# A change to a kernel

A Trainium2 kernel in raw Bass. Each change is traced through the code before it is run; then its result is given, and at the end why.

## The inputs

From the reference program:

~~~python
kernel_name = 'mk_cond_resid_d2_seqx_r4_dc1de0'
~~~

The reference program's inputs, by name, type and shape:

~~~text
x: float32 [16, 256, 256]
cond_64: float32 [16, 64]
mask_BxS_bf1: bool [16, 256]
L0_cond_g_norm: float32 [256]
L0_cond_Wq: float32 [256, 1024]
L0_cond_Wkv: float32 [256, 128]
L0_cond_q_scale: float32 [64]
L0_cond_k_scale: float32 [64]
L0_cond_null_attn_bias: float32 [16]
L0_cond_w0: float32 [1, 256]
L0_cond_b0: float32 [256]
L0_cond_g0: float32 [256]
L0_cond_w1: float32 [256, 256]
L0_cond_b1: float32 [256]
L0_cond_g1: float32 [256]
L0_cond_w2: float32 [256, 16]
L0_cond_b2: float32 [16]
L0_cond_Wout: float32 [1024, 256]
L0_cond_g_out: float32 [256]
L1_cond_wt: float32 [8, 256]
L1_cond_wg: float32 [8, 64]
L1_cond_w_gate: float32 [8, 256, 128]
L1_cond_w_up: float32 [8, 256, 128]
L1_cond_w_down: float32 [8, 128, 256]
L1_cond_sw_gate: float32 [256, 256]
L1_cond_sw_up: float32 [256, 256]
L1_cond_sw_down: float32 [256, 256]
~~~

## The kernel

This version passes the check below. Parts that the changes do not touch are left out, as marked.

~~~python
from contextlib import ExitStack
import numpy as np
import concourse.bass as bass
from concourse import mybir
ALU = mybir.AluOpType
ACT = mybir.ActivationFunctionType
AX = mybir.AxisListType.X
F32 = mybir.dt.float32
BF16 = mybir.dt.bfloat16
F32R = mybir.dt.float32r
U8 = mybir.dt.uint8
U32 = mybir.dt.uint32
I32 = mybir.dt.int32
P = 128
B, N, D = 16, 256, 256
HEADS, DH = 16, 64
PAIRS = HEADS // 2
KC = D // P
E, SHARED = 8, 2
BLOCKS = E + SHARED
COND = 64
NULL_ROWS = 64
TOK = 512
TILES = TOK // P
BB = TOK // N
ROUNDS = B * N // TOK
GROUPS = 4
STEPS = 4
ALL = GROUPS * STEPS
GH = 2 * STEPS
KVN = 2 * DH + HEADS
LN_EPS = 1e-5
# ... lines 33 to 41 stand in the diff
    te.matmul(dst, a_lo, b_hi, start=False, stop=False)
    return te.matmul(dst, a_hi, b_lo, start=False, stop=stop)
class Events:
    def __init__(self, sem, per, base=0):
        self.sem, self.per, self.base = sem, per, base
    def at(self, r, c):
        return r * self.per + (c + self.base)
def need(eng, ev, r, c):
    value = ev.at(r, c)
    if isinstance(value, int) and value <= ev.base:
        return
    eng.wait_ge(ev.sem, value)
def stand(eng, waited):
    eng.sem_inc(waited, 1)
class Chain:
    def __init__(self, ev):
        self.ev, self.r, self.c = ev, 0, 0
    def start(self, r):
        self.r, self.c = r, 0
    def link(self, eng, ins):
        self.c += 1
        assert self.c <= self.ev.per
        ins.then_inc(self.ev.sem, 1)
# ... lines 65 to 73 stand in the diff
    out_t = out.rearrange("(r t p) d -> r p t d", t=TILES, p=P)
    with ExitStack() as ctx:
        def sb(name, shape, dt=F32):
            return ctx.enter_context(nc.sbuf_tensor(name, shape, dt))
        def ps(name, shape):
            return ctx.enter_context(nc.psum_tensor(name, shape, F32))
        def events(name, per, base=0):
# ... lines 81 to 88 stand in the diff
        null_bias = sb("null_bias", [P, HEADS])
        Unull = sb("Unull", [P, D])
# ... lines 91 to 93 left out
        ident = sb("ident", [P, P])
# ... lines 95 to 99 left out
        xnT = [sb(f"xnT_{part}", [P, KC, TOK], F32R) for part in ("hi", "lo")]
# ... lines 101 to 105 left out
        T_SIZE = 2 * GH * (N + 1 + P + 1)
        work = sb("work", [P, T_SIZE])
# ... lines 108 to 114 stand in the diff
              for i in range(2)]
        T0 = [work[:, 2 * GH * (N + 1) + i * GH * (P + 1):2 * GH * (N + 1) + (i + 1) * GH * (P + 1)]
# ... lines 117 to 131 left out
        kss = sb("kss", [P, TILES])
        rk = sb("rk", [P, TILES])
# ... lines 134 to 144 stand in the diff
        lgx = sb("lgx", [P, TILES])
        lgc = sb("lgc", [P, TILES, E])
# ... lines 147 to 153 left out
        oh1 = sb("oh1", [P, TILES, E])
        oh2 = sb("oh2", [P, TILES, E])
# ... lines 156 to 173 stand in the diff
        pst = misc[:, 8:20].rearrange("p (t s) -> p t s", t=2)
        pmv = misc[:, 20:24].rearrange("p (t s) -> p t s", t=2)
# ... lines 176 to 190 left out
        Wq_in = qs[:, 0:KC, :]
        wprod = qs[:, KC:2 * KC, :].rearrange("p c (h d) -> p (c h) d", h=HEADS)
        Wkvn_in = work[:, 4096:4096 + KC * KVN].rearrange("p (c k) -> p c k", c=KC)
        psS = ps("psS", [P, 2, 512])
# ... lines 195 to 202 stand in the diff
        pre_v = events("pre_v", 0)
        pre_p = events("pre_p", 0)
# ... lines 205 to 216 stand in the diff
        mk_done = events("mk_done", 1)
        kss_done = events("kss_done", 1)
# ... lines 219 to 226 left out
        pt0_done = events("pt0_done", GROUPS * STEPS)
        pn_done = events("pn_done", GROUPS)
# ... lines 229 to 235 stand in the diff
        ysum = events("ysum", TILES, 1)
        vchain = {n: Chain(events("v_" + n, k)) for n, k in
# ... lines 238 to 241 left out
        sq_done = events("sq_done", TILES)
# ... lines 243 to 246 left out
        x1T_a = events("x1T_a", 1)
        lex_done = events("lex_done", 1)
        wT_done = events("wT_done", 1)
# ... lines 250 to 255 left out
        hw_done = events("hw_done", E, 1)
# ... lines 257 to 267 left out
        x1T_ps = events("x1T_ps", 2)
# ... lines 269 to 275 stand in the diff
        PRE_SMALL = 16 * 12
# ... lines 277 to 280 left out
        def _(sp):
            sp.sem_inc(wscr_in.sem, wscr_in.base)
            sp.sem_inc(out_in.sem, out_in.base)
            sp.dma_start(rows_b, rows[0:5, :].rearrange("n d -> (n d)").rearrange("(a m) -> a m", a=1)
                         .to_broadcast([P, 5 * D])).then_inc(ld_small.sem, 16)
            sp.dma_start(gout[:], rows[5:6, :].to_broadcast([P, D])).then_inc(ld_small.sem, 16)
            sp.dma_start(smalls_b[:, 0:224], smalls.to_broadcast([P, 224])).then_inc(ld_small.sem, 16)
            sp.dma_start(w1s, w1).then_inc(ld_small.sem, 16)
            sp.dma_start(w2s, w2).then_inc(ld_small.sem, 16)
            sp.dma_start(vnull[0:DH, :], condR[1:2, :].rearrange("a d -> d a")).then_inc(ld_small.sem, 16)
            sp.dma_start(vnull[DH:P, :], condR[1:2, :].rearrange("a d -> d a")).then_inc(ld_small.sem, 16)
            sp.dma_start(gn, gnorm).then_inc(ld_small.sem, 16)
            sp.dma_start(condTs, condT).then_inc(ld_small.sem, 16)
            sp.dma_start(wgTs, wgT).then_inc(ld_small.sem, 16)
            sp.dma_start(Wt[:], wt).then_inc(ld_small.sem, 16)
            sp.dma_start(Wkvn_in[:, :, 0:2 * DH], wkv).then_inc(ld_small.sem, 16)
            def load_norm_x(r):
                need(sp, xn_done, r - 1, TILES)
                stand(sp, waited_sp)
                sp.dma_start(xin[:], x_t[r]).then_inc(xin_in.sem, 16)
            def load_round(r):
                need(sp, mk_done, r - 1, 1)
                stand(sp, waited_sp)
                sp.dma_start(mask8[:], mask[:, bass.ds(r * TOK, TOK)]).then_inc(mask_in.sem, 16)
# ... lines 305 to 311 stand in the diff
                stand(sp, waited_sp)
                sp.dma_start(wscr.ap(), WT[:]).then_inc(wscr_in.sem, 16)
                sp.wait_ge(wscr_in.sem, wscr_in.at(m, 16))
                for e in range(E):
                    if e >= WB_RING:
                        need(sp, hw_done, m, e - WB_RING + 1)
# ... lines 318 to 330 stand in the diff
            sp.wait_ge(pre_d.sem, 16)
            sp.dma_start(bscr2.ap().rearrange("p h j -> h p j"),
                         bass.AP(tensor=bscr, offset=P - 1, ap=[[2 * N, HEADS], [-1, P], [1, N]])) \
# ... lines 334 to 348 stand in the diff
        @block.gpsimd
        def _(pool):
            pool.sem_inc(hw_done.sem, hw_done.base)
            pool.memset(ident[:], 0.0).then_inc(pre_p.sem, 1)
            pool.memset(neghalf[:], -0.5).then_inc(pre_p.sem, 1)
            pool.iota(posi[:], pattern=[[-P, 2]], base=N - 1, channel_multiplier=-1).then_inc(pre_p.sem, 1)
            pool.iota(iota8i[:], pattern=[[1, E]], base=0, channel_multiplier=0).then_inc(pre_p.sem, 1)
# ... lines 356 to 360 left out
            pool.tensor_tensor(nrs, nss, neghalf[:, 0:1], ALU.pow).then_inc(pre_p.sem, 1)
# ... lines 362 to 367 stand in the diff
            def attention(r, moe, following):
                need(pool, kss_done, r, 1)
                pool.tensor_tensor(rk[:], kss[:], neghalf[:, 0:TILES], ALU.pow).then_inc(rk_done.sem, 1)
# ... lines 371 to 391 stand in the diff
                    norm_x(following)
            def weigh(m, k):
# ... lines 394 to 400 stand in the diff
            with pool.Fori(1, ROUNDS - 1) as r:
# ... lines 402 to 406 left out
        def _(act):
            for k, v in enumerate((V_SILU0, V_SILU1)):
                act.wait_ge(pre_v.sem, v)
                act.activation(pe, ph, ACT.Exp, scale=-1.0).then_inc(pre_a.sem, 1)
            def attention(r, moe):
                need(act, xnT_ps, r, 1)
                act.activation(xnT[0][:, 0, :], psT[:, 0, :], ACT.Copy).then_inc(xnT_a.sem, 1)
# ... lines 414 to 422 left out
                for t in range(TILES):
                    if t == 1:
                        need(act, kdT_ps, r, 1)
                        act.activation(KB[0:DH, :, 0, :], psO[0:DH, :].rearrange("p (b j) -> p b j", b=BB),
# ... lines 427 to 441 stand in the diff
                    need(act, qT_ps, r, 2 * t + 1)
# ... lines 443 to 455 stand in the diff
                sl = g % 2
# ... lines 457 to 466 left out
            def turned(r, n):
                need(act, pt1_ps, r, n + 1)
                need(act, pv_ps, r, n - 1)
                act.activation(PT[n % 2][:, :, P:3 * P], psT[:, 0, :].rearrange("p (h c) -> p h c", h=2),
# ... lines 471 to 484 stand in the diff
                act.activation(leaky[k % 2][:], psG[:], ACT.Relu, scale=(1 - LEAKY) / LEAKY) \
                    .then_inc(relu_done.sem, 1)
# ... lines 487 to 495 left out
        def _(dve):
            for ev in (leaky_done, h_done, ysum):
                dve.sem_inc(ev.sem, ev.base)
            count = [0]
            def pre(ins):
                count[0] += 1
                ins.then_inc(pre_v.sem, 1)
                dve.wait_ge(pre_v.sem, count[0])
                return count[0]
# ... lines 505 to 564 left out
            n = pre(dve.tensor_copy(relbuf[:, 0:N], psO[0:HEADS, 0:N]))
# ... lines 566 to 572 stand in the diff
                                      None, ALU.mult))
            pre(dve.tensor_tensor(wprod, Wq_in.rearrange("p c (h d) -> p (c h) d", h=HEADS),
                                  knull.unsqueeze(1).to_broadcast([P, KC * HEADS, DH]), ALU.mult))
            pre(dve.tensor_reduce(wnull, wprod, AX, ALU.add))
            pre(dve.tensor_copy(Wkvn_in[:, :, 2 * DH:], wnull.rearrange("p (c h) -> p c h", c=KC)))
            for src, cols in ((Wkvn_in, slice(0, KVN)), (Wq_in, slice(KVN, KVN + HEADS * DH))):
# ... lines 579 to 585 stand in the diff
                ch = vchain["ln1"]
# ... lines 587 to 591 left out
                stand(dve, waited)
# ... lines 593 to 596 left out
                dve.tensor_scalar(ve[:], mv[:, :, 1], LN_EPS, None, ALU.add).then_inc(ln_var.sem, 1)
            def norm_x(r):
                need(dve, rstd_done, r, 1)
                for t in range(TILES):
                    dve.tensor_scalar(xn[:, t, :], xin[:, t, :], mv[:, t, 0:1], rstd[:, t:t + 1],
                                      ALU.subtract, ALU.mult).then_inc(xn_done.sem, 1)
            def attention(r, moe, following):
                need(dve, xnT_ps, r, 2)
                dve.tensor_copy(xnT[0][:, 1, :], psT[:, 1, :]).then_inc(xnT_v.sem, 1)
                for c, ev in ((0, xnT_a), (1, xnT_v)):
                    need(dve, ev, r, 1)
                    dve.tensor_tensor(xnT[1][:, c, :], psT[:, c, :], xnT[0][:, c, :].bitcast(F32),
                                      ALU.subtract).then_inc(xnT_v.sem, 1)
# ... lines 610 to 617 stand in the diff
                ch.link(dve, dve.tensor_tensor(ksq[:], kvs[:, :, 0:DH], kvs[:, :, 0:DH], ALU.mult))
# ... lines 619 to 624 left out
                for i in range(2):
                    ins = dve.tensor_tensor(kd[:, :, i, :], kn[:], qk_scale[:].unsqueeze(1)
# ... lines 627 to 630 left out
                for t in range(TILES):
                    if t == 1:
# ... lines 633 to 640 stand in the diff
                    if t >= 1:
# ... lines 642 to 646 left out
                ch.link(dve, dve.tensor_tensor(null_s[:], null_s[:], null_bias[:].unsqueeze(1)
# ... lines 648 to 668 stand in the diff
                        turned(r, n - LAG)
# ... lines 670 to 679 left out
                stand(dve, waited)
# ... lines 681 to 684 left out
                dve.tensor_scalar(ve2[:], mv2[:, :, 1], LN_EPS, None, ALU.add).then_inc(y_var.sem, 1)
# ... lines 686 to 755 left out
            def router(m):
                ch = vchain["router"]
                ch.start(m)
# ... lines 759 to 765 stand in the diff
                dve.tensor_tensor(lgc[:], lg[:], lgx[:].unsqueeze(2).to_broadcast([P, TILES, E]),
                                  ALU.subtract).then_inc(lg_done.sem, 1)
# ... lines 768 to 772 left out
                stand(dve, waited)
# ... lines 774 to 776 left out
                stand(dve, waited)
# ... lines 778 to 790 left out
                ch.link(dve, dve.tensor_tensor(wsel[:], oh1[:], score[:], ALU.mult))
# ... lines 792 to 808 stand in the diff
            with dve.Fori(1, ROUNDS - 1) as r:
# ... lines 810 to 825 stand in the diff
                .then_inc(pre_t.sem, 1)
            for layer in range(2):
                te.wait_ge(pre_v.sem, (V_ACT0, V_ACT1)[layer])
                for t in range(2):
                    for c in range(KC):
                        mm = te.transpose(psS[:, layer, c * N + t * P:c * N + (t + 1) * P],
                                          ph[:, t, c * P:(c + 1) * P], ident[:])
                mm.then_inc(pre_t.sem, 1)
                te.wait_ge(pre_v.sem, (V_HT0, V_HT1)[layer])
                w, n = ((w1s, D), (w2s, HEADS))[layer]
                for t in range(2):
                    for c in range(KC):
                        mm = te.matmul(psT[:, layer, t * n:(t + 1) * n], phT[:, c, t * P:(t + 1) * P],
                                       w[:, c, :], start=(c == 0), stop=(c == KC - 1))
                mm.then_inc(pre_t.sem, 1)
            te.wait_ge(pre_v.sem, V_REL)
# ... lines 842 to 850 stand in the diff
            def attention(r, moe):
                need(te, xn_done, r, TILES)
                for c in range(KC):
                    for t in range(TILES):
                        mm = te.transpose(psT[:, c, t * P:(t + 1) * P], xn[:, t, c * P:(c + 1) * P], ident[:])
                    mm.then_inc(xnT_ps.sem, 1)
# ... lines 857 to 860 left out
                for t in range(TILES):
                    for c in range(KC):
                        mm = products(te, psT[:, t // 2, (t % 2) * 2 * P:(t % 2 + 1) * 2 * P],
                                      [part[:, c, t * P:(t + 1) * P] for part in xnT],
                                      [part[:, c, 0:2 * P] for part in Wqkv], c == 0, c == KC - 1)
                    if t % 2 == 1:
                        mm.then_inc(kv_ps.sem, 1)
# ... lines 868 to 870 left out
                for t in range(TILES):
                    if t == 1:
                        need(te, kvs_done, r, 2)
                        need(te, kd_done, r, 1)
                        for tt in range(TILES):
                            mm = te.transpose(psO[:, tt * P:(tt + 1) * P],
                                              kd[:, tt, :, :].rearrange("p a d -> p (a d)"), ident[:])
                        mm.then_inc(kdT_ps.sem, 1)
                    if t == 3 and moe is not None:
                        turn_weights(moe)
                    if t >= 2:
# ... lines 882 to 896 stand in the diff
                    need(te, qn_done, r, t + 1)
                    if n >= 4:
                        need(te, qT_a if half == 0 else qT_v, r, t - 1)
                    for q in range(4):
# ... lines 901 to 908 stand in the diff
                need(te, kb_v, r, 1)
                need(te, mk_done, r, 1)
# ... lines 911 to 918 stand in the diff
                        value(r, n - LAG - 1)
# ... lines 920 to 923 left out
                for t in range(TILES):
                    dst = psS[:, t // 2, (t % 2) * D:(t % 2 + 1) * D]
                    for p in range(PAIRS):
# ... lines 927 to 934 stand in the diff
                q0 = bb * N
# ... lines 936 to 944 left out
            def turn(r, n):
# ... lines 946 to 949 left out
                for i in range(2):
                    for j in range(2):
                        mm = te.transpose(psT[:, 0, (2 * i + j) * P:(2 * i + j + 1) * P],
                                          T1[sl][:, 2 * s + i, j * P:(j + 1) * P], ident[:])
                mm.then_inc(pt1_ps.sem, 1)
# ... lines 955 to 957 left out
                for i in range(2):
                    mm = te.transpose(psT[:, 1, i * P:(i + 1) * P], T0[sl][:, 2 * s + i, 0:P], ident[:])
                if s == STEPS - 1:
                    te.transpose(psT[0:GH, 1, 2 * P:3 * P], T0[sl][:, :, P], ident[:])
                    mm = te.transpose(psT[0:GH, 1, 3 * P:4 * P], T1[sl][:, :, N], ident[:])
                mm.then_inc(pt0_ps.sem, 1)
            def value(r, n):
# ... lines 965 to 971 left out
                for i in range(2):
                    mm = te.matmul(psO[i * DH:(i + 1) * DH, P:N], kvs[:, 2 * bb + 1, DH:2 * DH],
                                   PT[n % 2][:, i, N:N + P], start=False, stop=True)
                mm.then_inc(pv_ps.sem, 1)
# ... lines 976 to 1020 stand in the diff
            m = ROUNDS - 1
            turn_x1(m)
# ... lines 1023 to 1030 stand in the diff
    a = {k: np.asarray(v) for k, v in a.items()}
    def chunks(w):
# ... lines 1033 to 1039 stand in the diff
        "condT": cond.T,
        "condR": cond,
        "mask": a["mask_BxS_bf1"].reshape(1, B * N).view(np.uint8),
# ... lines 1043 to 1050 stand in the diff
        "gnorm": a["L0_cond_g_norm"].reshape(KC, P).T,
        "rows": np.stack([a["L0_cond_w0"][0], a["L0_cond_b0"], a["L0_cond_g0"], a["L0_cond_b1"],
# ... lines 1053 to 1068 left out
~~~

## The check

Each version is built for the chip and then run in the instruction-level simulator with its race detector on. The run must end, and the outputs must be finite and agree with the reference within bounds. A version can fail by a data race, a semaphore race, a deadlock, NaN or inf, wrong values, a read of memory that it has not written, or a refusal by the build. The simulator fills memory that was never written with NaN and refuses most reads of bytes that still belong to an earlier tile.

## Change 1, to the kernel above

~~~diff
--- before.py
+++ after.py
@@ -33,9 +33,13 @@
 BIG = 1e30
 LEAKY = 0.01
 ORDER = list(range(E, BLOCKS)) + list(range(E))
-WB_RING = 4
+WB_RING = 2
+H_RING = 3
+W_RING = 3
 LAG = 4
-AT_STEP = {0: 6, 2: 7, 16: 8, 18: 9}
+GATE_AT = {0: 5, 3: 6, 6: 7, 9: 8, 12: 9}
+UP_AT = {1: 5, 4: 6, 7: 7, 10: 8, 13: 9}
+DOWN_AT = {0: 2, 3: 3, 6: 4, 9: 5, 12: 6, 15: 7, 17: 8, 19: 9}
 def products(te, dst, a, b, start, stop):
     (a_hi, a_lo), (b_hi, b_lo) = a, b
     te.matmul(dst, a_hi, b_hi, start=start, stop=False)
@@ -65,9 +69,10 @@
         eng.wait_ge(self.ev.sem, self.ev.at(self.r, self.c))
     def end(self):
         assert self.c == self.ev.per, (self.c, self.ev.per)
-def attention_moe(nc, x, condT, condR, mask, wq, wkv, wout, wgate, wup, wdown, wt, wgT, gnorm,
+def attention_moe(nc, x, condT, condR, mask, wq, wkv, wout, wgu, wdown, wt, wgT, gnorm,
                   rows, smalls, w1, w2, out):
     wscr = nc.dram_tensor("wscr", (E, TOK), F32, kind="Internal")
+    wexp = nc.dram_tensor("wexp", (BLOCKS, P, 2, 2, KC, P), F32, kind="Internal")
     bscr = nc.dram_tensor("bscr", (HEADS, 2 * N), F32, kind="Internal")
     bscr2 = nc.dram_tensor("bscr2", (P, HEADS, N), F32, kind="Internal")
     x_t = x.rearrange("(r t p) d -> r p t d", t=TILES, p=P)
@@ -81,8 +86,6 @@
             return Events(ctx.enter_context(nc.semaphore(name)), per, base)
         Wqkv = [sb(f"Wqkv_{part}", [P, KC, KVN + HEADS * DH], F32R) for part in ("hi", "lo")]
         Wout = sb("Wout", [P, PAIRS, D])
-        Wg = sb("Wg", [P, KC, BLOCKS, P])
-        Wu = sb("Wu", [P, KC, BLOCKS, P])
         Wd = sb("Wd", [P, BLOCKS, D])
         Wt = sb("Wt", [P, KC, E])
         bias = sb("bias", [P, HEADS, N])
@@ -108,7 +111,7 @@
         qs = work[:, 0:TILES * HEADS * DH].rearrange("p (t c) -> p t c", t=TILES)
         xn = qs[:, 0, :].rearrange("p (t d) -> p t d", t=TILES)
         yo = qs[:, 1, :].rearrange("p (t d) -> p t d", t=TILES)
-        sq = sb("sq", [P, HEADS * DH])
+        sq = work[:, 2 * GH * (N + 1):2 * GH * (N + 1) + HEADS * DH]
         qT = sb("qT", [P, PAIRS, TOK])
         null_s = sb("null_s", [P, TILES, HEADS])
         T1 = [work[:, i * GH * (N + 1):(i + 1) * GH * (N + 1)].rearrange("p (h j) -> p h j", h=GH)
@@ -134,11 +137,12 @@
         kn = sb("kn", [P, TILES, DH])
         qss = sb("qss", [P, TILES, HEADS])
         rq = sb("rq", [P, TILES, HEADS])
-        yn = sq[:].rearrange("p (t d) -> p t d", t=TILES)
+        yn = sq.rearrange("p (t d) -> p t d", t=TILES)
         x1 = sb("x1", [P, TILES, D])
-        x1T = sb("x1T", [P, KC, TOK])
+        x1T = [sb(f"x1T_{part}", [P, KC, TOK], F32R) for part in ("hi", "lo")]
+        Wgu = sb("Wgu", [P, W_RING, 2, 2, KC, P], F32R)
         leaky = [sb(f"leaky{i}", [P, TOK]) for i in range(2)]
-        H = sb("H", [P, BLOCKS, TOK])
+        H = sb("H", [P, H_RING, TOK])
         Wb = sb("Wb", [P, WB_RING, TOK])
         WT = sb("WT", [E, TOK])
         lg = sb("lg", [P, TILES, E])
@@ -156,18 +160,20 @@
         tsum = sb("tsum", [P, TILES])
         trec = sb("trec", [P, TILES])
         wsel = sb("wsel", [P, TILES, E])
+        flatq = qT[:, :, :].rearrange("p q t -> p (q t)")
         flatH = H[:, :, :].rearrange("p b t -> p (b t)")
-        rows_b = flatH[:, 0:5 * D].rearrange("p (n d) -> p n d", n=5)
-        smalls_b = flatH[:, 1280:1536]
-        w1s = flatH[:, 1536:2048].rearrange("p (c d) -> p c d", c=KC)
-        w2s = flatH[:, 2048:2080].rearrange("p (c h) -> p c h", c=KC)
-        ph = flatH[:, 2080:2592].rearrange("p (t d) -> p t d", t=2)
-        pe = flatH[:, 2592:3104].rearrange("p (t d) -> p t d", t=2)
-        phT = flatH[:, 3104:3616].rearrange("p (c n) -> p c n", c=KC)
-        vn_flat = flatH[:, 3616:3616 + PAIRS * NULL_ROWS]
+        rows_b = flatq[:, 0:5 * D].rearrange("p (n d) -> p n d", n=5)
+        smalls_b = flatq[:, 1280:1536]
+        wgu_in = flatq[:, 1536:3584].rearrange("p (s w c m) -> p s w c m", s=4, w=2, c=KC)
+        misc = flatq[:, 3584:4096]
+        w1s = flatH[:, 0:512].rearrange("p (c d) -> p c d", c=KC)
+        ph = flatH[:, 512:1024].rearrange("p (t d) -> p t d", t=2)
+        pe = flatH[:, 1024:1536].rearrange("p (t d) -> p t d", t=2)
+        phT = work[:, 4608:5120].rearrange("p (c n) -> p c n", c=KC)
+        vn_flat = work[:, 5120:5120 + PAIRS * NULL_ROWS]
         vn_cols = vn_flat.rearrange("p (q m) -> p q m", q=PAIRS)
-        relbuf = flatH[0:HEADS, 4128:4128 + 2 * N]
-        misc = flatH[:, 4640:5120]
+        relbuf = work[0:HEADS, 5632:5632 + 2 * N]
+        w2s = misc[:, 480:512].rearrange("p (c h) -> p c h", c=KC)
         vnull = misc[:, 0:1]
         gn = misc[:, 1:3]
         pos = misc[:, 3:5]
@@ -195,8 +201,7 @@
         psT = ps("psT", [P, 2, 512])
         psO = ps("psO", [P, 512])
         psG = ps("psG", [P, 512])
-        psU = ps("psU", [P, 512])
-        psY = ps("psY", [P, 512])
+        psY = ps("psY", [P, 2, 512])
         banks4 = [psS[:, 0, :], psS[:, 1, :], psT[:, 0, :], psT[:, 1, :]]
         ld_w = events("ld_w", 0)
         ld_small = events("ld_small", 0)
@@ -205,12 +210,17 @@
         pre_t = events("pre_t", 0)
         pre_a = events("pre_a", 0)
         pre_d = events("pre_d", 0)
+        wraw_in = [events(f"wraw_in{i}", 0) for i in range(4)]
+        pre_w = events("pre_w", 0)
+        parts_done = events("parts_done", 0)
+        parts_out = [events(f"parts_out{i}", 0) for i in range(W_RING)]
         xin_in = events("xin_in", 16)
         xres_in = events("xres_in", 16)
         mask_in = events("mask_in", 16)
         wscr_in = events("wscr_in", 16, 16)
         wb_in = [events(f"wb_in{i}", 16 * (E // WB_RING)) for i in range(WB_RING)]
         out_in = events("out_in", 16, 16)
+        wgu_ld = [events(f"wgu_ld{i}", 16 * len(range(i, BLOCKS, W_RING))) for i in range(W_RING)]
         ln_var = events("ln_var", 1)
         xn_done = events("xn_done", TILES)
         xnT_v = events("xnT_v", 3)
@@ -229,7 +239,7 @@
         o_done = events("o_done", GROUPS * STEPS)
         y_var = events("y_var", 1)
         x1_done = events("x1_done", TILES)
-        x1T_v = events("x1T_v", 1)
+        x1T_v = events("x1T_v", 3)
         lg_done = events("lg_done", 1)
         leaky_done = events("leaky_done", BLOCKS, 1)
         h_done = events("h_done", BLOCKS, 1)
@@ -269,7 +279,8 @@
         lg_ps = events("lg_ps", 1)
         wT_ps = events("wT_ps", 1)
         g_ps = events("g_ps", BLOCKS)
-        u_ps = events("u_ps", BLOCKS)
+        u_ps = events("u_ps", BLOCKS, W_RING)
+        h_used = events("h_used", BLOCKS - 1)
         down_ps = events("down_ps", TILES)
         waited = ctx.enter_context(nc.semaphore("waited"))
         waited_sp = ctx.enter_context(nc.semaphore("waited_sp"))
@@ -305,7 +316,13 @@
                 need(sp, x1_done, r - 1, TILES)
                 stand(sp, waited_sp)
                 sp.dma_start(xres[:], x_t[r]).then_inc(xres_in.sem, 16)
+            def load_weights(m, k):
+                need(sp, u_ps, m, k + 1 - W_RING)
+                stand(sp, waited_sp)
+                sp.dma_start(Wgu[:, k % W_RING].bitcast(F32), wexp.ap()[ORDER[k]]).then_inc(wgu_ld[k % W_RING].sem, 16)
             def experts(m):
+                for k in range(W_RING, 2 * W_RING):
+                    load_weights(m, k)
                 need(sp, hw_done, m - 1, E)
                 stand(sp, waited_sp)
                 need(sp, wT_done, m, 1)
@@ -318,13 +335,15 @@
                         stand(sp, waited_sp)
                     sp.dma_start(Wb[:, e % WB_RING, :], wscr.ap()[e:e + 1, :].to_broadcast([P, TOK])) \
                         .then_inc(wb_in[e % WB_RING].sem, 16)
+                    if 1 <= e <= BLOCKS - 2 * W_RING:
+                        load_weights(m, 2 * W_RING + e - 1)
             def store(m):
                 need(sp, ysum, m, TILES)
                 stand(sp, waited_sp)
                 sp.dma_start(out_t[m], yo).then_inc(out_in.sem, 16)
             load_norm_x(0)
             load_round(0)
-            for dst, src in ((Wq_in, wq), (Wg[:], wgate), (Wu[:], wup), (Wd[:], wdown), (Wout[:], wout)):
+            for dst, src in ((Wq_in, wq), (Wout[:], wout), (Wd[:], wdown)):
                 sp.dma_start(dst, src).then_inc(ld_w.sem, 16)
             sp.wait_ge(pre_v.sem, V_RB)
             sp.dma_start(bscr.ap(), relbuf).then_inc(pre_d.sem, 16)
@@ -334,15 +353,32 @@
                 .then_inc(pre_d.sem, 16)
             sp.wait_ge(pre_d.sem, 32)
             sp.dma_start(bias[:], bscr2.ap()).then_inc(pre_d.sem, 16)
+            for e in range(BLOCKS + W_RING):
+                if e < BLOCKS:
+                    if e >= 4:
+                        sp.wait_ge(parts_done.sem, e - 3)
+                    sp.dma_start(wgu_in[:, e % 4], wgu[e]).then_inc(wraw_in[e % 4].sem, 16)
+                if e >= W_RING:
+                    sp.wait_ge(parts_done.sem, e - W_RING + 1)
+                    sp.dma_start(wexp.ap()[e - W_RING], Wgu[:, (e - W_RING) % W_RING].bitcast(F32)) \
+                        .then_inc(parts_out[(e - W_RING) % W_RING].sem, 16)
+            for i in range(W_RING):
+                sp.wait_ge(parts_out[i].sem, 16 * len(range(i, BLOCKS, W_RING)))
             load_norm_x(1)
             with sp.Fori(1, ROUNDS - 1) as r:
+                for k in range(W_RING):
+                    load_weights(r - 1, k)
+                load_norm_x(r + 1)
                 load_round(r)
                 experts(r - 1)
-                load_norm_x(r + 1)
                 store(r - 1)
+            for k in range(W_RING):
+                load_weights(ROUNDS - 2, k)
             load_round(ROUNDS - 1)
             experts(ROUNDS - 2)
             store(ROUNDS - 2)
+            for k in range(W_RING):
+                load_weights(ROUNDS - 1, k)
             experts(ROUNDS - 1)
             store(ROUNDS - 1)
             sp.wait_ge(out_in.sem, out_in.at(ROUNDS, 0))
@@ -362,6 +398,15 @@
             for k in (V_VAR0, V_VAR1):
                 pool.wait_ge(pre_v.sem, k)
                 pool.tensor_tensor(prs, pve, neghalf[:, 0:2], ALU.pow).then_inc(pre_p.sem, 1)
+            for e in range(BLOCKS):
+                pool.wait_ge(wraw_in[e % 4].sem, 16 * (e // 4 + 1))
+                if e >= W_RING:
+                    pool.wait_ge(parts_out[e % W_RING].sem, 16 * (e // W_RING))
+                slot = Wgu[:, e % W_RING]
+                pool.tensor_copy(slot[:, 0], wgu_in[:, e % 4]).then_inc(pre_w.sem, 1)
+                pool.wait_ge(pre_w.sem, e + 1)
+                pool.tensor_tensor(slot[:, 1], wgu_in[:, e % 4], slot[:, 0].bitcast(F32), ALU.subtract) \
+                    .then_inc(parts_done.sem, 1)
             def norm_x(r):
                 need(pool, ln_var, r, 1)
                 pool.tensor_tensor(rstd[:], ve[:], neghalf[:, 0:TILES], ALU.pow).then_inc(rstd_done.sem, 1)
@@ -371,21 +416,19 @@
                 for t in range(TILES):
                     need(pool, qss_done, r, t + 1)
                     pool.tensor_tensor(rq[:, t, :], qss[:, t, :], neghalf[:], ALU.pow).then_inc(rq_done.sem, 1)
-                weighed = SHARED
+                if moe is not None:
+                    for k in range(SHARED, 5):
+                        weigh(moe, k)
                 for n in range(ALL):
                     g, st = n // STEPS, n % STEPS
                     sl, hs = g % 2, slice(2 * st, 2 * st + 2)
+                    if moe is not None and n in UP_AT:
+                        weigh(moe, UP_AT[n])
                     need(pool, rden_done, r, n + 1)
                     pool.tensor_tensor(T1[sl][:, hs, :], T1[sl][:, hs, :], rden[sl][:, 1, hs].unsqueeze(2)
                                        .to_broadcast([P, 2, N + 1]), ALU.mult)
                     pool.tensor_tensor(T0[sl][:, hs, :], T0[sl][:, hs, :], rden[sl][:, 0, hs].unsqueeze(2)
                                        .to_broadcast([P, 2, P + 1]), ALU.mult).then_inc(norm_done.sem, 1)
-                    if moe is not None and n % 2 == 1 and weighed < 8:
-                        weigh(moe, weighed)
-                        weighed += 1
-                if moe is not None:
-                    weigh(moe, 8)
-                    weigh(moe, 9)
                 need(pool, y_var, r, 1)
                 pool.tensor_tensor(rstd2[:], ve2[:], neghalf[:, 0:TILES], ALU.pow).then_inc(rstd2_done.sem, 1)
                 if following is not None:
@@ -394,7 +437,7 @@
                 e = ORDER[k]
                 need(pool, h_done, m, k + 1)
                 need(pool, wb_in[e % WB_RING], m, 16 * (e // WB_RING + 1))
-                pool.tensor_tensor(H[:, e, :], H[:, e, :], Wb[:, e % WB_RING, :], ALU.mult) \
+                pool.tensor_tensor(H[:, k % H_RING, :], H[:, k % H_RING, :], Wb[:, e % WB_RING, :], ALU.mult) \
                     .then_inc(hw_done.sem, 1)
             norm_x(0)
             attention(0, None, 1)
@@ -427,15 +470,15 @@
                                        ACT.Copy).then_inc(kb_a.sem, 1)
                     if t == 3 and moe is not None:
                         weights(moe)
+                    if moe is not None:
+                        gate(moe, t)
                     src = (psS if t % 2 == 0 else psT)[:, :, :].rearrange("p a c -> p (a c)")
                     need(act, q_ps, r, t + 1)
                     need(act, qss_done, r, t)
-                    act.activation(sq[:], src, ACT.Square).then_inc(sq_done.sem, 1)
+                    act.activation(sq, src, ACT.Square).then_inc(sq_done.sem, 1)
                     if t == 1 and moe is not None:
                         need(act, out_in, moe, 0)
                     act.activation(qs[:, t, :], src, ACT.Copy).then_inc(qs_done.sem, 1)
-                    if moe is not None:
-                        gate(moe, t)
                 if moe is not None:
                     gate(moe, 4)
                 for t in range(TILES):
@@ -443,13 +486,11 @@
                     act.activation(qT[:, 0:4, t * P:(t + 1) * P],
                                    banks4[2 * t % 4].rearrange("p (q i) -> p q i", q=4), ACT.Copy) \
                         .then_inc(qT_a.sem, 1)
-                if moe is not None:
-                    gate(moe, 5)
                 for n in range(ALL + LAG):
                     if n < ALL:
                         exps(r, n // STEPS, n % STEPS)
-                    if moe is not None and n in AT_STEP:
-                        gate(moe, AT_STEP[n])
+                    if moe is not None and n in GATE_AT:
+                        gate(moe, GATE_AT[n])
                     if n >= LAG:
                         turned(r, n - LAG)
             def exps(r, g, s):
@@ -471,14 +512,14 @@
                                ACT.Copy).then_inc(pt1_done.sem, 1)
             def route(m):
                 need(act, x1T_ps, m, 1)
-                act.activation(x1T[:, 0, :], psG[:], ACT.Copy).then_inc(x1T_a.sem, 1)
+                act.activation(x1T[0][:, 0, :], psG[:], ACT.Copy).then_inc(x1T_a.sem, 1)
             def softmax(m):
                 need(act, lg_done, m, 1)
                 act.activation(lex[:], lgc[:], ACT.Exp, scale=0.5).then_inc(lex_done.sem, 1)
             def weights(m):
                 need(act, wT_ps, m, 1)
                 need(act, wscr_in, m - 1, 16)
-                act.activation(WT[:], psY[0:E, :], ACT.Copy).then_inc(wT_done.sem, 1)
+                act.activation(WT[:], psO[0:E, :], ACT.Copy).then_inc(wT_done.sem, 1)
             def gate(m, k):
                 need(act, g_ps, m, k + 1)
                 need(act, h_done, m, max(k - 1, 0))
@@ -566,7 +607,7 @@
             assert n == V_RB, n
             dve.wait_ge(pre_t.sem, 1)
             pre(dve.tensor_copy(cond_logits[:].rearrange("p b e -> p (b e)"), psG[:, 0:B * E]))
-            dve.wait_ge(ld_w.sem, 80)
+            dve.wait_ge(ld_w.sem, 48)
             for c in range(KC):
                 pre(dve.tensor_scalar(Wq_in[:, c, :], Wq_in[:, c, :], gn[:, c:c + 1], None, ALU.mult))
                 pre(dve.tensor_scalar(Wkvn_in[:, c, 0:2 * DH], Wkvn_in[:, c, 0:2 * DH], gn[:, c:c + 1],
@@ -579,7 +620,7 @@
                 pre(dve.tensor_copy(Wqkv[0][:, :, cols], src))
                 pre(dve.tensor_tensor(Wqkv[1][:, :, cols], src, Wqkv[0][:, :, cols].bitcast(F32), ALU.subtract))
             dve.wait_ge(pre_t.sem, 7)
-            n = pre(dve.tensor_copy(Unull[0:NULL_ROWS, :], psU[0:NULL_ROWS, 0:D]))
+            n = pre(dve.tensor_copy(Unull[0:NULL_ROWS, :], psY[0:NULL_ROWS, 0, 0:D]))
             assert n == V_ALL, n
             dve.wait_ge(pre_d.sem, 48)
             def norm_stats(r):
@@ -610,8 +651,7 @@
                 need(dve, mask_in, r, 16)
                 dve.tensor_scalar(MK[0:1, :], mask8[:], -BIG, BIG, ALU.mult, ALU.add).then_inc(mk_done.sem, 1)
                 if moe is not None:
-                    need(dve, x1T_ps, moe, 2)
-                    dve.tensor_copy(x1T[:, 1, :], psU[:]).then_inc(x1T_v.sem, 1)
+                    x1_parts(moe)
                 ch = vchain["knorm"]
                 ch.start(r)
                 need(dve, kvs_done, r, 2)
@@ -633,8 +673,10 @@
                         need(dve, kdT_ps, r, 1)
                         dve.tensor_copy(KB[DH:P, :, 1, :], psO[DH:P, :].rearrange("p (b j) -> p b j", b=BB)) \
                             .then_inc(kb_v.sem, 1)
+                    if moe is not None:
+                        leak(moe, t)
                     need(dve, sq_done, r, t + 1)
-                    dve.tensor_reduce(qss[:, t, :], sq[:].rearrange("p (h d) -> p h d", h=HEADS), AX, ALU.add) \
+                    dve.tensor_reduce(qss[:, t, :], sq.rearrange("p (h d) -> p h d", h=HEADS), AX, ALU.add) \
                         .then_inc(qss_done.sem, 1)
                     if moe is not None:
                         hidden(moe, t)
@@ -648,21 +690,22 @@
                                                .to_broadcast([P, TILES, HEADS]), ALU.add))
                 ch.end()
                 if moe is not None:
+                    leak(moe, 4)
                     hidden(moe, 4)
                 for t in range(TILES):
                     need(dve, qT_ps, r, 2 * t + 2)
                     dve.tensor_copy(qT[:, 4:8, t * P:(t + 1) * P],
                                     banks4[(2 * t + 1) % 4].rearrange("p (q i) -> p q i", q=4)) \
                         .then_inc(qT_v.sem, 1)
-                if moe is not None:
-                    hidden(moe, 5)
                 for n in range(ALL + LAG + 1):
                     if n < ALL:
                         if n % STEPS == 0:
                             null_scores(r, n // STEPS)
                         scores(r, n // STEPS, n % STEPS)
-                    if moe is not None and n in AT_STEP:
-                        hidden(moe, AT_STEP[n])
+                    if moe is not None and n in GATE_AT:
+                        leak(moe, GATE_AT[n])
+                    if moe is not None and n in UP_AT:
+                        hidden(moe, UP_AT[n])
                     if 1 <= n <= ALL:
                         rdens(r, n - 1)
                     if LAG <= n < ALL + LAG:
@@ -759,7 +802,7 @@
                 need(dve, lg_ps, m, 1)
                 ch.link(dve, dve.tensor_tensor(
                     lg[:].rearrange("p (b t) e -> p b t e", b=BB),
-                    psY[:, 0:TILES * E].rearrange("p (b t e) -> p b t e", b=BB, e=E),
+                    psG[:, 0:TILES * E].rearrange("p (b t e) -> p b t e", b=BB, e=E),
                     cond_logits[:, bass.ds(m * BB, BB), :].unsqueeze(2).to_broadcast([P, BB, TILES // BB, E]),
                     ALU.add))
                 ch.link(dve, dve.tensor_reduce(lgx[:], lg[:], AX, ALU.max))
@@ -792,17 +835,27 @@
                 ch.link(dve, dve.tensor_tensor(oh2[:], wsel[:], trec[:].unsqueeze(2)
                                                .to_broadcast([P, TILES, E]), ALU.mult))
                 ch.end()
-            def hidden(m, k):
+            def x1_parts(m):
+                need(dve, x1T_ps, m, 2)
+                dve.tensor_copy(x1T[0][:, 1, :], psO[:]).then_inc(x1T_v.sem, 1)
+                for c, bank, ev in ((0, psG, x1T_a), (1, psO, x1T_v)):
+                    need(dve, ev, m, 1)
+                    dve.tensor_tensor(x1T[1][:, c, :], bank[:], x1T[0][:, c, :].bitcast(F32),
+                                      ALU.subtract).then_inc(x1T_v.sem, 1)
+            def leak(m, k):
                 need(dve, relu_done, m, k + 1)
                 dve.tensor_tensor(leaky[k % 2][:], psG[:], leaky[k % 2][:], ALU.add).then_inc(leaky_done.sem, 1)
+            def hidden(m, k):
                 need(dve, u_ps, m, k + 1)
                 need(dve, leaky_done, m, k + 1)
-                dve.scalar_tensor_tensor(H[:, ORDER[k], :], psU[:], LEAKY, leaky[k % 2][:],
+                if k >= H_RING:
+                    need(dve, h_used, m, k + 1 - H_RING)
+                dve.scalar_tensor_tensor(H[:, k % H_RING, :], psG[:], LEAKY, leaky[k % 2][:],
                                          ALU.mult, ALU.mult).then_inc(h_done.sem, 1)
             def sums(m, t):
                 need(dve, down_ps, m, t + 1)
-                dve.tensor_tensor(yo[:, t, :], x1[:, t, :], (psY, psG, psU, psY)[t][:, 0:D], ALU.add) \
-                    .then_inc(ysum.sem, 1)
+                dve.tensor_tensor(yo[:, t, :], x1[:, t, :], psY[:, t // 2, (t % 2) * D:(t % 2 + 1) * D],
+                                  ALU.add).then_inc(ysum.sem, 1)
             norm_stats(0)
             norm_x(0)
             attention(0, None, 1)
@@ -810,16 +863,17 @@
                 attention(r, r - 1, r + 1)
             attention(ROUNDS - 1, ROUNDS - 2, None)
             m = ROUNDS - 1
-            need(dve, x1T_ps, m, 2)
-            dve.tensor_copy(x1T[:, 1, :], psU[:]).then_inc(x1T_v.sem, 1)
+            x1_parts(m)
             router(m)
             for k in range(BLOCKS):
+                leak(m, k)
                 hidden(m, k)
             need(dve, out_in, m, 0)
             for t in range(TILES):
                 sums(m, t)
         @block.tensor
         def _(te):
+            te.sem_inc(u_ps.sem, u_ps.base)
             te.wait_ge(pre_v.sem, V_CX)
             te.wait_ge(pre_p.sem, 5)
             te.matmul(psG[:, 0:B * E], ones64, condx.rearrange("p b e -> p (b e)"), start=True, stop=True) \
@@ -842,9 +896,9 @@
             for t in range(2):
                 mm = te.transpose(psO[0:HEADS, t * P:(t + 1) * P], relb[:, t, :], ident[:])
             mm.then_inc(pre_t.sem, 1)
-            te.wait_ge(ld_w.sem, 80)
+            te.wait_ge(ld_w.sem, 48)
             for p in range(PAIRS):
-                mm = te.matmul(psU[0:NULL_ROWS, 0:D], vn_cols[:, p, :], Wout[:, p, :], start=(p == 0),
+                mm = te.matmul(psY[0:NULL_ROWS, 0, 0:D], vn_cols[:, p, :], Wout[:, p, :], start=(p == 0),
                                stop=(p == PAIRS - 1))
             mm.then_inc(pre_t.sem, 1)
             te.wait_ge(pre_v.sem, V_ALL)
@@ -882,15 +936,20 @@
                         need(te, qs_done, r, t - 1)
                     bank = psS if t % 2 == 0 else psT
                     for half in range(2):
+                        if half == 1 and moe is not None:
+                            gate(moe, t)
                         for c in range(KC):
                             mm = products(te, bank[:, half, :], [part[:, c, t * P:(t + 1) * P] for part in xnT],
                                           [part[:, c, KVN + half * 512:KVN + (half + 1) * 512] for part in Wqkv],
                                           c == 0, c == KC - 1)
                     mm.then_inc(q_ps.sem, 1)
                     if moe is not None:
-                        expert(moe, t)
+                        up(moe, t)
                 if moe is not None:
-                    expert(moe, 4)
+                    gate(moe, 4)
+                    down(moe, 0)
+                    up(moe, 4)
+                    down(moe, 1)
                 need(te, qs_done, r, TILES)
                 for n in range(2 * TILES):
                     t, half = n // 2, n % 2
@@ -901,8 +960,6 @@
                         mm = te.transpose(banks4[n % 4][:, q * P:(q + 1) * P],
                                           qs[:, t, (4 * half + q) * P:(4 * half + q + 1) * P], ident[:])
                     mm.then_inc(qT_ps.sem, 1)
-                if moe is not None:
-                    expert(moe, 5)
                 need(te, qT_a, r, TILES)
                 need(te, qT_v, r, TILES)
                 need(te, kb_a, r, 1)
@@ -911,8 +968,15 @@
                 for n in range(ALL + LAG + 1):
                     if n < ALL:
                         score(r, n // STEPS, n % STEPS)
-                    if moe is not None and n in AT_STEP:
-                        expert(moe, AT_STEP[n])
+                    if moe is not None:
+                        if n in GATE_AT:
+                            gate(moe, GATE_AT[n])
+                        if n in UP_AT:
+                            up(moe, UP_AT[n])
+                        if n in DOWN_AT:
+                            down(moe, DOWN_AT[n])
+                    if n == LAG and moe is not None:
+                        need(te, wT_done, moe, 1)
                     if LAG <= n < ALL + LAG:
                         turn(r, n - LAG)
                     if n > LAG:
@@ -927,8 +991,6 @@
                         te.matmul(dst, qT[:, p, t * P:(t + 1) * P], Wout[:, p, :], start=(p == 0), stop=False)
                     te.matmul(dst, PNT[:, t * P:(t + 1) * P], Unull[:], start=False, stop=True) \
                         .then_inc(wo_ps.sem, 1)
-                if moe is not None:
-                    down(moe)
             def score(r, g, s):
                 bb, p = g // 2, STEPS * (g % 2) + s
                 n = g * STEPS + s
@@ -976,45 +1038,52 @@
             def turn_x1(m):
                 need(te, x1_done, m, TILES)
                 need(te, ysum, m - 1, TILES)
-                for c, bank in ((0, psG), (1, psU)):
+                for c, bank in ((0, psG), (1, psO)):
                     for t in range(TILES):
                         mm = te.transpose(bank[:, t * P:(t + 1) * P], x1[:, t, c * P:(c + 1) * P], ident[:])
                     mm.then_inc(x1T_ps.sem, 1)
             def logits(m):
-                need(te, x1T_a, m, 1)
-                need(te, x1T_v, m, 1)
-                for t in range(TILES):
-                    for c in range(KC):
-                        mm = te.matmul(psY[:, t * E:(t + 1) * E], x1T[:, c, t * P:(t + 1) * P], Wt[:, c, :],
-                                       start=(c == 0), stop=(c == KC - 1))
+                need(te, x1T_v, m, 3)
+                for t in range(TILES):
+                    for i, part in enumerate(x1T):
+                        for c in range(KC):
+                            mm = te.matmul(psG[:, t * E:(t + 1) * E], part[:, c, t * P:(t + 1) * P].bitcast(F32),
+                                           Wt[:, c, :], start=(i == c == 0), stop=(i == 1 and c == KC - 1))
                 mm.then_inc(lg_ps.sem, 1)
             def turn_weights(m):
                 te.wait_ge(vchain["router"].ev.sem, vchain["router"].ev.at(m, vchain["router"].ev.per))
                 for t in range(TILES):
-                    mm = te.transpose(psY[0:E, t * P:(t + 1) * P], oh2[:, t, :], ident[:])
+                    mm = te.transpose(psO[0:E, t * P:(t + 1) * P], oh2[:, t, :], ident[:])
                 mm.then_inc(wT_ps.sem, 1)
-            def expert(m, k):
-                e = ORDER[k]
-                need(te, leaky_done, m, k)
+            def gate_up(m, k, w):
                 for c in range(KC):
-                    mm = te.matmul(psG[:], Wg[:, c, e, :], x1T[:, c, :], start=(c == 0), stop=(c == KC - 1))
-                mm.then_inc(g_ps.sem, 1)
+                    mm = products(te, psG[:], [Wgu[:, k % W_RING, part, w, c, :] for part in range(2)],
+                                  [part[:, c, :] for part in x1T], c == 0, c == KC - 1)
+                return mm
+            def gate(m, k):
+                need(te, wgu_ld[k % W_RING], m, 16 * (k // W_RING + 1))
+                if k == 0:
+                    te.wait_ge(vchain["router"].ev.sem, vchain["router"].ev.at(m, 1))
                 need(te, h_done, m, k)
-                for c in range(KC):
-                    mm = te.matmul(psU[:], Wu[:, c, e, :], x1T[:, c, :], start=(c == 0), stop=(c == KC - 1))
-                mm.then_inc(u_ps.sem, 1)
-            def down(m):
-                need(te, leaky_done, m, BLOCKS)
-                need(te, h_done, m, BLOCKS)
-                need(te, hw_done, m, E)
-                need(te, wT_done, m, 1)
-                for t in range(TILES):
-                    if t == TILES - 1:
-                        need(te, ysum, m, 1)
-                    for k, e in enumerate(ORDER):
-                        mm = te.matmul((psY, psG, psU, psY)[t][:, 0:D], H[:, e, t * P:(t + 1) * P], Wd[:, e, :],
-                                       start=(k == 0), stop=(k == BLOCKS - 1))
-                    mm.then_inc(down_ps.sem, 1)
+                gate_up(m, k, 0).then_inc(g_ps.sem, 1)
+            def up(m, k):
+                need(te, leaky_done, m, k + 1)
+                gate_up(m, k, 1).then_inc(u_ps.sem, 1)
+            def down(m, k):
+                if k < SHARED:
+                    need(te, h_done, m, k + 1)
+                else:
+                    need(te, hw_done, m, k + 1 - SHARED)
+                if k == 0:
+                    need(te, ysum, m - 1, TILES)
+                for t in range(TILES):
+                    mm = te.matmul(psY[:, t // 2, (t % 2) * D:(t % 2 + 1) * D],
+                                   H[:, k % H_RING, t * P:(t + 1) * P], Wd[:, ORDER[k], :],
+                                   start=(k == 0 and t % 2 == 0), stop=(k == BLOCKS - 1), skip_group_check=True)
+                    if k == BLOCKS - 1:
+                        mm.then_inc(down_ps.sem, 1)
+                if k < BLOCKS - 1:
+                    mm.then_inc(h_used.sem, 1)
             attention(0, None)
             with te.Fori(1, ROUNDS) as r:
                 attention(r, r - 1)
@@ -1023,8 +1092,12 @@
             logits(m)
             turn_weights(m)
             for k in range(BLOCKS):
-                expert(m, k)
-            down(m)
+                gate(m, k)
+                if k >= 2:
+                    down(m, k - 2)
+                up(m, k)
+            down(m, BLOCKS - 2)
+            down(m, BLOCKS - 1)
 def kernel(**a):
     import concourse.bacc as bacc
     from concourse.bass_utils import run_bass_kernel_spmd
@@ -1033,7 +1106,7 @@
         return w.reshape(-1, P, w.shape[-1]).transpose(1, 0, 2)
     def blocks(w, shared):
         both = np.concatenate([w, shared.reshape(D, SHARED, P).transpose(1, 0, 2)])
-        return both.reshape(BLOCKS, KC, P, P).transpose(2, 1, 0, 3)
+        return both.reshape(BLOCKS, KC, P, P).transpose(0, 2, 1, 3)
     cond = a["cond_64"]
     arrays = {
         "x": a["x"].reshape(B * N, D),
@@ -1043,8 +1116,8 @@
         "wq": chunks(a["L0_cond_Wq"]),
         "wkv": chunks(a["L0_cond_Wkv"]),
         "wout": chunks(a["L0_cond_Wout"]),
-        "wgate": blocks(a["L1_cond_w_gate"], a["L1_cond_sw_gate"]),
-        "wup": blocks(a["L1_cond_w_up"], a["L1_cond_sw_up"]),
+        "wgu": np.stack([blocks(a["L1_cond_w_gate"], a["L1_cond_sw_gate"]),
+                         blocks(a["L1_cond_w_up"], a["L1_cond_sw_up"])], 2),
         "wdown": np.concatenate([a["L1_cond_w_down"], a["L1_cond_sw_down"].reshape(SHARED, P, D)]).transpose(1, 0, 2),
         "wt": chunks(a["L1_cond_wt"].T),
         "wgT": a["L1_cond_wg"].T,
~~~

### Trace

1. Hunks, in order.
 - Constants: WB_RING 4→2, H_RING = W_RING = 3, and the tables GATE_AT, UP_AT and DOWN_AT replace AT_STEP.
 - DRAM: wexp is added, and one input wgu replaces wgate and wup.
 - SBUF: Wg and Wu go; sq moves into work; x1T becomes hi/lo; Wgu is a ring of 3; H shrinks from 10 slots to 3; the setup views move to qT, H and work.
 - PSUM: psU goes, and psY becomes two banks.
 - Semaphores: wraw_in, pre_w, parts_done, parts_out, wgu_ld and h_used are new; u_ps gets base 3; x1T_v gets 3 per round.
 - SP: load_weights, the split/store preamble, and load_norm_x moved.
 - Pool: the splitting of weights, and weigh moved.
 - ACT: gate moved before Square, and WT read from psO.
 - DVE: x1_parts, leak, and hidden with an h_used wait.
 - TE: expert becomes gate and up, and down becomes per block.
 - Host arrays follow.

2. Space. In bytes per partition: Wg and Wu −20480, sq −4096, H −14336, Wb −4096, x1T +4096, Wgu +12288. The net is −26624. PSUM is psS 2 + psT 2 + psO 1 + psG 1 + psY 2 = 8 banks, exactly the eight the Trainium skill gives in its PSUM page. Both fit.

3. Setup views. qT holds 4096 columns: rows_b 0–1280, smalls_b 1280–1536, wgu_in 1536–3584, misc 3584–4096, with w2s in misc's last 32. H holds 1536: w1s, ph, pe. In work, Wkvn_in is 4096–4384, phT 4608–5120, vn_flat 5120–5632 and relbuf 5632–6144, under T_SIZE 6176. Nothing printed overlaps. Could round 0 write qT while Pool still reads wgu_in? The qT copies follow the transposes of qn, which depend on rq from Pool, issued after the splitting loop. The `qn_done` wait closes that, though the DVE line using rq is left out.

4. Splitting preamble. SP loads raw slots 0–3, and at e = 3 waits parts_done 1 and stores block 0. At e = 4 it waits parts_done 1 before reusing raw slot 0. Pool at e = 3 waits parts_out[0] ≥ 16, which SP's e = 3 trip supplies. On the last trips SP waits parts_done 8, 9 and 10. The counts agree. The DMA reloads write Wgu through a `.bitcast(F32)` view, so no casting DMA arises on the SP queue; whether the build objects to later F32R reads is not settled by the printed lines.

5. Wgu ring over rounds. Is slot 0 safe at the start of round m, since block 9 also uses slot 0 and `need(sp, u_ps, m, k + 1 - W_RING)` with k = 0 asks only for block 7 of m−1? The load follows `store(m - 1)`, whose wait on ysum needs the final down, issued after up(9). That orders it. wgu_ld per-round totals are 64, 48 and 48, matching 4, 3 and 3 loads.

6. psG sharing. gate(k) writes psG, ACT's relu reads it, leak reads it after relu_done, up(k) waits leaky_done k+1, hidden reads it, and gate(k+1) waits h_done k+1. The logits in psG are protected by the router's first-link wait before gate(0). Each writer waits for the previous readers.

7. psO sharing. x1T chunk 1 goes to psO; logits waits x1T_v 3, by which time both psO reads are finished. turn_weights at t = 3 writes psO after the K transposes' readers: TE's gate(2) has waited for hidden(1), which follows the DVE KB copy and, through relu_done 2, the ACT one. wT_done is waited at n = LAG, before the first value at n = 5. No race here.

8. psY. One start per bank, at k = 0 and t even. The t odd half finds its bits cleared and overwrites. The Trainium skill's PSUM page allows this idiom for disjoint columns. Reuse waits for `need(te, ysum, m - 1, TILES)`.

9. H ring, the new wait in hidden. The lines are `if k >= H_RING:` and `need(dve, h_used, m, k + 1 - H_RING)`. h_used has base 0 and 9 per round, incremented only by `mm.then_inc(h_used.sem, 1)` in down. Does TE issue each down early enough? Take attention(1, 0, …), m = 0, where h_done begins at its base, 1.
 - t = 0: gate(0), up(0), hidden(0): h_done 2.
 - t = 1: gate(1) waits h_done ≥ 2; hidden(1): h_done 3.
 - t = 2: gate(2) waits ≥ 3; hidden(2): h_done 4.
 - t = 3: gate(3) waits ≥ 4 and passes; up(3) runs after leak(3). DVE reaches hidden(3), with k = 3, and waits h_used ≥ 0·9 + 1 = 1.
 - After the loop TE has, in this order, `gate(moe, 4)`, `down(moe, 0)`, `up(moe, 4)`, `down(moe, 1)`.
 gate(4) executes `need(te, h_done, m, k)`, that is h_done ≥ 0·10 + 4 + 1 = 5. h_done stands at 4 until hidden(3) completes.

10. Is there any other source? h_used ≥ 1 needs down(0), which sits behind gate(4) in TE's single instruction stream. h_done 5 needs hidden(3), which DVE holds at h_used. The printed t loop on TE calls only gate and up from the new functions, and DOWN_AT starts at block 2. The constant `value <= ev.base` shortcut does not apply: m is a loop register and the demanded value 1 exceeds base 0 anyway. TE and DVE wait on each other for ever.

11. The epilogue for comparison. There `down(m, k - 2)` is issued between gate(k) and up(k), so down(0) comes at k = 2, before gate(4), and hidden(3) is free. The fused loop's later steps also hold: down(2) and gate(5) are both at n = 0, and hidden(5) at n = 1 needs h_used 3. Only gate(4) ahead of down(0) is cyclic.

12. Other queues. Pool's weigh(3) needs h_done 4 + 1, so Pool also stalls behind hidden(3). ACT's gate(4) waits for g_ps 5. SP's loads 3–5 proceed, but none of them increments h_used. Nothing breaks the cycle.

13. Weighing. Memory, PSUM sharing and the semaphore counts close in the printed lines; the F32R reload leaves some doubt about the build. The cycle gate(4) → hidden(3) → down(0) → gate(4) occurs on every schedule, in the first fused round with m = 0. The forecast is a hang.

Verdict before the run: it deadlocks (chance of passing: 3 in 100).

### Result

The version deadlocked.

~~~text
DeadlockException: Deadlock detected!
simulate(): machine quiescent with 18 timeline(s) still parked — deadlock:
  Core 0: DVE waits for PE, PE waits for DVE.
  The program has branches, so an instruction said to be still to come may never run.
  Core 0: DVE is stuck at I-2069 (TensorScalarPtr, kernel.py:853): h_used (Sem189) is 0 and must be >= 1. PE I-3961 (Matmult, kernel.py:1080) would add 1, but comes 10 instructions after I-3950, where PE is stuck; 17 more instructions would add to it.
  Core 0: PE is stuck at I-3950 (Matmult, kernel.py:45): h_done (Sem147) is 4 and must be >= 5. DVE I-2021 (TensorScalarPtr, kernel.py:853) adds 1 on each pass of its loop, and DVE is stuck in that lo
~~~

## Trying a fix

Steps 9 and 10 found this fault. The message's DVE stop, `h_used` 0 of 1, is hidden(3); its PE stop, `h_done` 4 of 5, is gate(4), ahead of down(0). With a ring of three slots, the repair has to issue down(0) before gate(4); the ring wait in `hidden` is needed and stays.

~~~diff
--- before.py
+++ after.py
@@ -947,6 +947,6 @@
                         up(moe, t)
                 if moe is not None:
+                    down(moe, 0)
                     gate(moe, 4)
-                    down(moe, 0)
                     up(moe, 4)
                     down(moe, 1)
~~~

down(0) needs only h_done for block 0 and the previous round's `ysum`, so h_used reaches 1, hidden(3) runs and gate(4) passes. down(1) still follows up(4) and frees hidden(4). The table steps hold: each down(k) is issued no later than gate(k + 3). No count or size changes. What remains is a race or wrong value in later blocks that the hang hid, perhaps in left-out lines around the aliased `sq` and `yn`. Chance of passing: 80 in 100.

The patched version failed with a data race.

~~~text
PsumBankConflict: PSUM bank conflict (core 0): DVE READ(psY) and the earlier PE WRITE(psY) both use PSUM bank 6, partitions 0-31, and nothing orders them: the earlier instruction is PE instruction #4601 and engine DVE is only synchronized with PE instructions through #4600. Two engines may not access one 2048-byte PSUM bank within the same 32-partition quadrant at the same time, reads included and whether or not their bytes overlap (here partitions 0-127 on PE and 0-127 on DVE): the bank is one single-ported RAM per partition and the hardware does not arbitrate. On trn2 the NEFF runs to completion and NRT reports TRAINIUM_NC_ERROR_TYPE_PSUM_COLLISION (NRT_EXEC_COMPLETED_WITH_ERR, code 1004), a colliding read can return corrupted data and a colliding Activation or DVE write is mostly dropped; measured for every pairing of a PE write, an Activation read or write and a DVE read or write in one block, clean across quadrants and across banks. Order the two with a semaphore wait, or put them on different banks. (neuron-cc's scheduler fences such pairs, in a pass concourse does not run; Til
~~~

### A second try, on top of the first

The first fault is gone: the run now passes the old stop, and a race it hid shows. Each PSUM view before `psY` fills whole banks (psS 0 and 1, psT 2 and 3, psO 4, psG 5), so bank 6 is `psY[:, 0, :]`. Change 1 puts t = 0 and t = 1 there. `down` adds to `down_ps` after each t of the last block, but `sums` still waits for t + 1. At t = 0 DVE may read after PE #4600, while #4601, the t = 1 matmul, writes the same bank. Tiles 2 and 3 share bank 7 alike. The repair makes DVE wait for both writers of the bank: counts 2, 2, 4, 4. `psG` and `psO` hand over whole banks through `leaky_done`, `h_done`, `x1T_v` and `wT_done`. The message is cut after its advice.

~~~diff
--- before.py
+++ after.py
@@ -854,5 +854,5 @@
                                          ALU.mult, ALU.mult).then_inc(h_done.sem, 1)
             def sums(m, t):
-                need(dve, down_ps, m, t + 1)
+                need(dve, down_ps, m, 2 * (t // 2 + 1))
                 dve.tensor_tensor(yo[:, t, :], x1[:, t, :], psY[:, t // 2, (t % 2) * D:(t % 2 + 1) * D],
                                   ALU.add).then_inc(ysum.sem, 1)
~~~

sums(0) and sums(1) start after both writes to bank 6, sums(2) and sums(3) after both to bank 7, and PE can then be only in the other bank. The counts stay at most TILES, and `down` waits for nothing between its four tiles, so no new cycle appears. The next round's down(0) still waits for ysum. Left to fear are a race in later rounds or the epilogue, or wrong values. Chance of passing: 82 in 100.

The patched version passed the check.

The run confirms that the cycle is gone and that the reads of `psY` are ordered; the patched version was not run on a chip. It does not test either hunk alone. Both cure: `sums` changes only t = 0 and t = 2, which can no longer overlap the other tile's matmul in their bank. Adding to `down_ps` once per bank would also serve, with its count per round and the waits in `sums` changed to match. The first try's "each down(k) is issued no later than gate(k + 3)" is false: gate(3) precedes down(0). Against this cycle, the order that counts is down(k) before gate(k + 4).

## Why change 1 failed

The first fault is a cycle of semaphore waits between two in-order instruction streams, as the trace found. The rule is the code's own program order plus its semaphore counts. Before the change `H` had a slot for each of the ten blocks, so `hidden` waited for no `down`. A chip would hang too, since neither of the two waits can ever be met.

The second fault comes under the bank rule of the Trainium skill's PSUM page: TensorE and VectorE may not use one bank and quadrant at once, whatever bytes they touch. Before the change `(psY, psG, psU, psY)[t]` gave neighbouring tiles different banks, and TE waited for the first sum before it wrote `psY` again for the last tile. With two tiles in one bank, each tile's read must be ordered against the other tile's write: the reader waits for both writes, or the second write waits for the first read, as it did before the change.

The trace in hindsight. The forecast was right. Steps 9 and 10 decided it. Step 13 claims too much where it says that PSUM sharing closes: the second run refused the read of `psY` in `sums`. Recounted: the −26624 bytes, the end of the views under 6176, and the 64, 48 and 48 semaphore counts per round. Step 11's claim that only this order is cyclic holds for the printed tables, which the patched version keeps.

Step 4 left open whether the build accepts the F32R reload; the failing version reached the simulator, so the build took it. Step 3 rested on a left-out line for rq. Step 8 tested TE's side of psY only, not the DVE reads in `sums`; the deadlock came before those, so the race showed only once the cycle was gone.

To carry over. When a per-item buffer becomes a ring of R slots, write down each engine's order of waits for item R. On its own engine, the consumer that frees slot 0 must be issued before any wait that depends on item R being produced. When two tiles come to share a PSUM bank, order each read on another engine against the other tile's write: let the reader wait for both writes, or hold back the second write until the first read is done.
